# A change to a kernel

A Trainium2 kernel in raw Bass. Each change is traced through the code before it is run; then its result is given, and at the end why.

## The inputs

From the reference program:

~~~python
kernel_name = 'mk_gnn_resnorm_d4_gnn_r16_52db4a'
~~~

The reference program's inputs, by name, type and shape:

~~~text
x: float32 [6250, 64]
src: int32 [200000]
dst: int32 [200000]
edge_attr_32: float32 [200000, 32]
edge_weight: float32 [200000]
L0_gnn_W1: float32 [64, 256]
L0_gnn_al1: float32 [4, 64]
L0_gnn_ar1: float32 [4, 64]
L0_gnn_b1: float32 [4, 64]
L0_gnn_W2: float32 [64, 256]
L0_gnn_al2: float32 [4, 64]
L0_gnn_ar2: float32 [4, 64]
L0_gnn_b2: float32 [4, 64]
L1_gnn_W0: float32 [64, 64]
L1_gnn_b0: float32 [64]
L1_gnn_W1: float32 [64, 64]
L1_gnn_b1: float32 [64]
L1_gnn_W2: float32 [64, 64]
L1_gnn_b2: float32 [64]
L1_gnn_Wf: float32 [256, 64]
L1_gnn_bf: float32 [64]
L3_gnn_W1: float32 [64, 64]
L3_gnn_b1: float32 [64]
L3_gnn_We1: float32 [32, 64]
L3_gnn_be1: float32 [64]
L3_gnn_bias1: float32 [64]
L3_gnn_W2: float32 [64, 64]
L3_gnn_b2: float32 [64]
L3_gnn_We2: float32 [32, 64]
L3_gnn_be2: float32 [64]
L3_gnn_bias2: float32 [64]
L3_gnn_g1: float32 [64]
L3_gnn_beta1: float32 [64]
L3_gnn_g2: float32 [64]
L3_gnn_beta2: float32 [64]
~~~

## The kernel

This version passes the check below. Parts that the changes do not touch are left out, as marked.

~~~python
import numpy as np
import concourse.bass as bass
from concourse import mybir
from contextlib import ExitStack
F32 = mybir.dt.float32
I32 = mybir.dt.int32
F16 = mybir.dt.float16
BF16 = mybir.dt.bfloat16
ALU = mybir.AluOpType
ACT = mybir.ActivationFunctionType
AX = mybir.AxisListType
N = 6250
E = 200000
F = 64
H = 4
ED = 32
P = 128
EC = 1568
EP = P * EC
WN = 10
WG = 5
NG = 5
GN = WN * WG
BN = GN * NG
NT = BN // 2
T = N // NT
B = N // BN
NW = N // WN
NGR = N // GN
CH = 3
CAP = CH * P
WH = H * WN
TW = 3
KEY = 512
REC = 5
XC = F + 1 + H
EF = ED + 2
AGG = F + 1
QC = 1 + 2 * F
GS = 3
OHS = 5
KILO = 1024
TH = T // 2
# ... lines 44 to 49 stand in the diff
BLK = P * BK
# ... lines 51 to 57 stand in the diff
BN_EPS = 1e-05
def build(nc, a):
    ctx = ExitStack()
    with ctx:
        def dram(name, shape, dt=F32):
            return nc.dram_tensor(name, shape, dt, kind="Internal").ap()
        def sem(name):
            return ctx.enter_context(nc.semaphore(name))
        rec_d = dram("rec_d", [EP, REC])
        max_d = dram("max_d", [1, NW * WH])
# ... lines 68 to 71 left out
        adj_w_d = dram("adj_w_d", [NGR, P, 2, 2, TH, GN], F16)
        adj_c_d = dram("adj_c_d", [NGR, P, T, GN], F16)
# ... lines 74 to 91 left out
        def new(parts, *dims):
            off = top[0]
            top[0] += (int(np.prod(dims)) + 7) // 8 * 8
            return at(off, parts, *dims)
# ... lines 96 to 105 left out
        seg_t = new(EF, N)
        small_off = top[0]
        win_node = new(P, NW)
        win_key = new(P, NW)
# ... lines 110 to 119 left out
        pace_row = new(1, 2, NBLK).bitcast(I32)
# ... lines 121 to 123 left out
        gbias = new(NT, H * F)
        rec_sl = new(P, NG, WG, CH * REC)
        ef_sl = new(P, 3, WG, CH * EF)
# ... lines 127 to 141 stand in the diff
        top_o = new(P, 3, WH)
        ov_agg = new(AGG, WH)
        oh_top = top[0]
# ... lines 145 to 147 left out
        stage_w = new(P, 3, 2 * T * GN // 2).bitcast(F16).rearrange("p s (h l t n) -> p s h l t n", h=2, l=2, n=GN)
        stage_c = new(P, 3, T * GN // 2).bitcast(F16).rearrange("p s (t n) -> p s t n", n=GN)
# ... lines 150 to 158 left out
        part = new(P, EC // 2).bitcast(F16)
        ptrb = new(NT, NW + 1)
        iota_nw = new(NT, NW)
# ... lines 162 to 168 stand in the diff
        itf = new(NT, 4, 5)
        iti = new(NT, 4, 5).bitcast(I32)
        ptr_i = new(NT, 5).bitcast(I32)
# ... lines 172 to 186 left out
        nover, cum, offv = (at(items_off + i * 640, NT, NW) for i in range(3))
# ... lines 188 to 242 left out
        bank = [ctx.enter_context(nc.psum_tensor(f"bank{i}", [P, 512], F32)) for i in range(8)]
        def bc(ap, axis, n):
            v = ap.unsqueeze(axis)
            shape = list(v.shape)
            shape[axis] = n
            return v.to_broadcast(shape)
        S = {}
        def s(name):
            if name not in S:
                S[name] = sem(name)
            return S[name]
        for names in (
            "dve_step hi_evacuated prep_step consts_made pool_const  idx_here msg_ready edges_loaded heads_loaded weights_loaded x_loaded rec_stored "
# ... lines 256 to 262 stand in the diff
            "ov_cleared ov_zeroed ex_loaded ex_psum ex_done cnt_evacuated low_free top_x top_xt top_xb x_hl x_low cv_self cv_psum cv_aggc cv_y cv_ev cv_yT cv_yTc cv_f cv_done bn_sum bn_mean bn_var bn_std "
        ).split():
            s(names)
        rec_loaded = [sem(f"rec_loaded{i}") for i in range(NG)]
        rec_used = [sem(f"rec_used{i}") for i in range(NG)]
        gathered = [sem(f"gathered{i}") for i in range(RING)]
        msg_stored = [sem(f"msg_stored{i}") for i in range(RING)]
        rows_loaded = [sem(f"rows_loaded{i}") for i in range(GS)]
        top_stored = [sem(f"top_stored{i}") for i in range(2)]
# ... lines 272 to 278 stand in the diff
        cv_loaded = [sem(f"cv_loaded{i}") for i in range(NSL)]
        cv_used = [sem(f"cv_used{i}") for i in range(NSL)]
        block = ctx.enter_context(nc.Block())
# ... lines 282 to 285 left out
        def flat(ap):
            k = len(ap.shape) - 1
            if k == 1:
                return ap
            names = "abcde"[:k]
            return ap.rearrange(f"p {' '.join(names)} -> p ({' '.join(names)})")
        def wait_reg(eng, semaphore, value):
            eng.wait_ge(semaphore, value)
            eng.sem_inc(s(f"passed_{'sp' if eng is nc.sync else 'pool'}"), 1)
# ... lines 295 to 312 left out
        def first(b):
            return isinstance(b, int) and b == 0
        PREP = {name: i + 1 for i, name in enumerate(("wgat_cleared", "v_made", "ptr_rows_wanted", "ew_max", "ew_top", "rec_made", "ptr_made", "items_made", "pace_made"))}
        def prep_sync(sp):
# ... lines 317 to 323 left out
            sp.dma_start(rec_d.rearrange("(j p c) f -> p j (c f)", p=P, c=BK), rec_all.rearrange("p (j c) f -> p j (c f)", c=BK)).then_inc(s("rec_stored"), 16)
# ... lines 325 to 345 left out
            sp.dma_start(pace_row, pace_d.unsqueeze(0)).then_inc(s("items_back"), 16)
# ... lines 347 to 367 left out
        def win_sync(sp, layer):
            sp.wait_ge(s("er_stored"), 16 * (layer + 1))
            for b in rounds(sp, B):
                for g in range(NG):
                    wait_reg(sp, rec_used[g], b + layer * B)
                    if g in ADJ[layer]:
                        wait_reg(sp, adj_used[g], b)
                    for w in range(WG):
                        off = sp.value_load(ptr_row[0:1, bass.ds(b * (NG * WG) + g * WG + w, 1)], min_val=0, max_val=EP - CAP)
                        sp.dma_start(rec_sl[:, g, w, :], edge_rows(rec_d, off)).then_inc(rec_loaded[g], 16)
                        if g in ADJ[layer]:
                            sp.dma_start(ef_sl[:, built_before(layer, g), w, :], edge_rows(a["edge_features"], off)).then_inc(adj_loaded[g], 16)
# ... lines 380 to 389 stand in the diff
            sp.wait_ge(s("msg_ready"), NBLK * (layer + 1))
            for g in range(NG):
                sp.wait_ge(win_stored[g], 16 * B * (layer + 1))
            for i in range(2):
                sp.wait_ge(top_stored[i], 16 * (NG_PAR[i] * B) * (layer + 1))
            for i in range(3):
                sp.wait_ge(adj_stored[i], stage_stores(layer + 1, 0, i))
        NG_PAR = ((NG + 1) // 2, NG // 2)
        ADJ = (tuple(range(0, NG, 2)), tuple(range(1, NG, 2)))
        ADJ_BASE = (0, B * len(ADJ[0]))
        def groups_before(layer, b, i):
            return b * len(ADJ[layer]) + (ADJ_BASE[layer] + i)
        def windows_before(layer, b, n):
            return b * (len(ADJ[layer]) * WG) + (ADJ_BASE[layer] * WG + n)
        def built_before(layer, g):
# ... lines 405 to 417 stand in the diff
        def adj_window(d, group, node):
            return d[bass.ds(group, 1), :, :, bass.ds(node, WN)].rearrange("a p t n -> p (a t) n")
        def weight_window(group, node, i):
# ... lines 421 to 423 left out
        def adj_overflow_sync(sp):
            count = sp.value_load(n_items, min_val=0, max_val=NW)
            with sp.If(count > 0):
                sp.wait_ge(s("ov_cleared"), 1)
                with sp.Fori(0, NGR) as group:
                    sp.dma_start(adj_k_d[bass.ds(group, 1), :, :, :].rearrange("a p t n -> p (a t n)"), zeros).then_inc(s("ov_zeroed"), 16)
                sp.wait_ge(s("ov_zeroed"), 16 * NGR)
                with sp.Fori(0, count) as k:
                    off = item(sp, 0, k, EP - CAP)
                    group = item(sp, 2, k, NGR - 1)
                    node = item(sp, 3, k, GN - WN)
                    sp.dma_start(rec_sl[:, 0, 0, :], edge_rows(rec_d, off)).then_inc(s("ov_loaded"), 16)
                    sp.dma_start(ef_sl[:, 0, 0, :], edge_rows(a["edge_features"], off)).then_inc(s("ov_loaded"), 16)
                    for i in range(4):
                        sp.dma_start(ov_w[:, i // 2, i % 2], weight_window(group, node, i)).then_inc(s("ov_loaded"), 16)
                    for d, o in ((adj_c_d, ov_c), (adj_k_d, ov_k)):
                        sp.dma_start(o.rearrange("p (t n) -> p t n", n=WN), adj_window(d, group, node)).then_inc(s("ov_loaded"), 16)
                    sp.wait_ge(s("ov_added"), k + 1)
                    for i in range(4):
                        sp.dma_start(weight_window(group, node, i), ov_w[:, i // 2, i % 2]).then_inc(s("ov_stored"), 16)
                    for d, o in ((adj_c_d, ov_c), (adj_k_d, ov_k)):
                        sp.dma_start(adj_window(d, group, node), o.rearrange("p (t n) -> p t n", n=WN)).then_inc(s("ov_stored"), 16)
                    wait_reg(sp, s("ov_stored"), k * 96 + 96)
        def agg_window(node):
            return agg_d[:, :, bass.ds(node, WN)]
        def win_overflow_sync(sp, layer):
            count = sp.value_load(n_items, min_val=0, max_val=NW)
            with sp.If(count > 0):
                with sp.Fori(0, count) as k:
# ... lines 453 to 455 left out
                    tops = max_d[:, bass.ds(win * WH, WH)]
                    sp.dma_start(rec_sl[:, 0, 0, :], edge_rows(rec_d, off)).then_inc(s("ga_loaded"), 16)
                    sp.dma_start(rows_sl[:, 0, 0].rearrange("p c x -> p (c x)"), edge_rows(msg_d, off)).then_inc(s("ga_loaded"), 16)
                    sp.dma_start(er_sl[:, 0, 0:WN * H], er_d[bass.ds(node, WN), :].rearrange("n h -> (n h)").unsqueeze(0).to_broadcast([P, WN * H])).then_inc(s("ga_loaded"), 16)
                    sp.dma_start(top_o[:, 0, :], tops.to_broadcast([P, WH])).then_inc(s("ga_loaded"), 16)
# ... lines 461 to 556 left out
        def blocks_pool(pool, layer):
            g_ = nc.gpsimd
            uses_before = [layer * len(range(i, NBLK, RING)) for i in range(RING)]
            def store(j, i, uses):
                wait_reg(pool, gathered[i], uses * (16 * BK) + 16 * BK)
                g_.dma_start(msg_d[bass.ds(j * BLK, BLK), :].rearrange("(p k) f -> p (k f)", k=BK), ring[:, i]).then_inc(msg_stored[i], 16)
            def ready(i, uses):
                wait_reg(pool, msg_stored[i], uses * 16 + 16)
# ... lines 565 to 578 stand in the diff
                        store(j - 1, (i - 1) % RING, former)
                    if former is not None and k == 3 * BK // 4:
                        ready((i - 1) % RING, former)
# ... lines 582 to 684 left out
        def items_vector(d):
# ... lines 686 to 717 left out
            d.drain()
            v.tensor_scalar(itf[:, 3, :], itf[:, 3, :], float(WN), None, ALU.mult)
            d.drain()
# ... lines 721 to 735 stand in the diff
            v.tensor_copy(pace_i, pace_f)
            d.drain().then_inc(s("prep_step"), 1)
        def logit_weights_vector(d):
# ... lines 739 to 760 left out
        def one_hots(d, slot, rec, key, c):
            v.tensor_scalar(col_oh[:, slot, c, :], iota_key, key, None, ALU.is_equal)
            v.tensor_scalar(row_oh[:, slot, c, 2, :], iota_lo, rec[:, c * REC + 1:c * REC + 2], None, ALU.is_equal)
# ... lines 764 to 783 stand in the diff
            m = top_e[:, 0:nw * WH].rearrange("p (w k) -> p w k", k=WH)
            lc = [lg[:, 0:nw, c].rearrange("p w h j -> p w (h j)") for c in range(CH)]
            v.scalar_tensor_tensor(m, lc[0], -0.1 * BIG, lc[1], ALU.max, ALU.max)
            d.drain()
# ... lines 788 to 793 stand in the diff
                v.tensor_reduce(top_s[0:k, i:i + 1], topt[0:k, i * P:(i + 1) * P], AX.X, ALU.max)
            d.drain()
            for i in range(-(-nw // TW)):
                k = min(TW, nw - i * TW) * WH
                v.tensor_scalar(diag[0:k, i, 0:k], ident[0:k, 0:k], top_s[0:k, i:i + 1], None, ALU.mult)
            d.drain()
        def weight_parts(d, parts, total):
            whole = total.rearrange("p (h t n) -> p h t n", h=2, n=WN)
            for h in range(2):
                v.tensor_scalar(parts[:, h, 0], whole[:, h], 1.0 / LOW, None, ALU.mult)
            d.drain()
            for h in range(2):
# ... lines 806 to 879 stand in the diff
            with d.If(count > 0):
                for i in range(3):
                    d.wait_ge(adj_stored[i], stage_stores(2, 0, i))
                v.memset(zeros, 0.0)
                d.drain().then_inc(s("ov_cleared"), 1)
                with d.Fori(0, count) as k:
                    win = item(d, 1, k, NW - 1)
# ... lines 887 to 893 stand in the diff
                    for h in range(2):
                        v.scalar_tensor_tensor(whole[:, h], ov_w[:, h, 0], LOW, ov_w[:, h, 1], ALU.mult, ALU.add)
# ... lines 896 to 1163 left out
            d.sem_inc(s("dve_step"), HEAD)
# ... lines 1165 to 1221 left out
        mm = nc.tensor.matmul
        def prep_tensor(pe):
            pe.wait_ge(s("consts_made"), 1)
            pe.wait_ge(s("prep_step"), PREP["ew_max"])
            mm(bank[6][0:1, 0:P], lhsT=ews[:, 3:4], rhs=ident, start=True, stop=True).then_inc(s("top_xt"), 1)
            pe.wait_ge(s("prep_step"), PREP["ew_top"])
            mm(bank[6][:, 256:257], lhsT=ones[0:1, :], rhs=ews[0:1, 2:3], start=True, stop=True).then_inc(s("top_xb"), 1)
            pe.wait_ge(s("xT_loaded"), 16)
            pe.wait_ge(s("prep_step"), PREP["v_made"])
# ... lines 1231 to 1241 stand in the diff
            for c in range(CH):
                last = mm(cb, lhsT=row_oh[:, slot, c, 2, :], rhs=col_oh[:, slot, c, :], start=(c == 0), stop=(c == CH - 1))
            return last
        def top_mms(nw):
            for i in range(-(-nw // TW)):
                k = min(TW, nw - i * TW) * WH
                last = mm(bank[5][0:k, i * P:(i + 1) * P], lhsT=top_e[:, i * TW * WH:i * TW * WH + k], rhs=ident, start=True, stop=True)
            return last
        def diag_mms(nw):
            for i in range(-(-nw // TW)):
                k = min(TW, nw - i * TW) * WH
                last = mm(bank[5][:, 2 * P + i * TW * WH:2 * P + i * TW * WH + k], lhsT=ones[0:k, :], rhs=diag[0:k, i, 0:k], start=True, stop=True)
            return last
        def agg_mms(out, g, w, par):
            for c in range(CH):
                last = mm(out, lhsT=rows_sl[:, g % GS, w, c, 0:AGG], rhs=grh[:, par, w * CH + c, :], start=(c == 0), stop=(c == CH - 1))
# ... lines 1258 to 1301 stand in the diff
            pe.wait_ge(s("seg_evacuated"), NGR)
            count = pe.value_load(n_items, min_val=0, max_val=NW)
            with pe.If(count > 0):
# ... lines 1305 to 1311 stand in the diff
            with pe.If(count > 0):
                with pe.Fori(0, count) as k:
                    kk = ga_base(pe, layer) + k
                    pe.wait_ge(s("ga_top"), kk + 1)
                    top_mms(1).then_inc(s("ga_topt"), 1)
                    pe.wait_ge(s("ga_diag"), kk + 1)
                    diag_mms(1).then_inc(s("ga_topp"), 1)
                    pe.wait_ge(s("ga_exp"), kk + 1)
                    agg_mms(bank[6][0:AGG, 0:WH], 0, 0, 0).then_inc(s("ga_psum"), 1)
# ... lines 1321 to 1368 left out
        def count_mms(out, slot, t, stop=False):
# ... lines 1370 to 1390 left out
        def conv_tensor(pe, n):
# ... lines 1392 to 1417 left out
            for i, u in batches(pe):
                b = i * UNIT + u
                k = b + n * B
                par = u % 2
# ... lines 1422 to 1457 left out
        def batch_norm_tensor(pe, l):
            for i in range(2):
                pe.wait_ge(s("bn_sum"), 2 * l + i + 1)
                mm(bank[6][0:NT, 0:F], lhsT=ones[0:NT, 0:NT], rhs=stat[:, 0, :], start=True, stop=True).then_inc(s("bn_mean"), 1)
# ... lines 1462 to 1479 left out
        act_ = nc.scalar.activation
        def weigh_rows(slot, rec):
            for c in range(CH):
                for i in range(2):
                    last = act_(row_oh[:, slot, c, i, :], row_oh[:, slot, c, 2, :], ACT.Copy, scale=rec[:, c * REC + 2 + i:c * REC + 3 + i])
# ... lines 1485 to 1553 stand in the diff
                with act.Fori(0, count) as k:
                    act.wait_ge(s("ov_onehot"), k + 1)
                    weigh_rows(0, rec_sl[:, 0, 0, :]).then_inc(s("ov_weighted"), 1)
        def win_overflow_scalar(act, layer):
            count = act.value_load(n_items, min_val=0, max_val=NW)
            with act.If(count > 0):
                with act.Fori(0, count) as k:
# ... lines 1561 to 1563 left out
                    act_(grh[:, 0, 0:CH, :], gd[:, 0, 0:CH, :], ACT.Exp).then_inc(s("ga_exp"), 1)
        def gat_scalar(act):
            def transposed(n):
                act.wait_ge(s("gat_hT"), n + 1)
                act_(hT, bank[4][0:F, 0:BN], ACT.Copy).then_inc(s("gat_hTc"), 1)
            for i in rounds(act, B // NG):
                for u in range(NG):
                    n = i * NG + u
                    act.wait_ge(s("gat_y"), n + 1)
                    act_(flat(yt[:, u]), flat(yv[:, u]), ACT.Tanh).then_inc(s("gat_tanh"), 1)
# ... lines 1574 to 1577 left out
        def std_scalar(act):
            std_count[0] += 1
            act.wait_ge(s("ln_var"), std_count[0])
            act_(colm[:, 2, :], colm[:, 1, :], ACT.Sqrt).then_inc(s("ln_std"), 1)
        def per_node_scalar(act):
            act.wait_ge(s("we_made"), 1)
            for b in rounds(act, B):
                act.wait_ge(s("pn_psum"), b)
                act_(segb, seg_t[:, bass.ds(b * BN, BN)], ACT.Copy).then_inc(s("pn_copied"), 1)
        def conv_scalar(act, n):
            def sums(par, k):
                act.wait_ge(s("cv_psum"), k + 1)
                act.wait_ge(s("cv_y"), k)
                act_(aggs, bank[par][:, 0:BN], ACT.Copy, scale=scl[:, n, 1:2]).then_inc(s("cv_aggc"), 1)
            for h in range(2):
                act.wait_ge(s("x_hl"), 2 * n + h + 1)
                t = slice(h * TH, (h + 1) * TH)
                act_(x_two[:, t, :], x_one[:, t, :], ACT.Copy, scale=1.0 / LOW).then_inc(s("x_low"), 1)
# ... lines 1596 to 1665 left out
~~~

## The check

Each version is built for the chip and then run in the instruction-level simulator with its race detector on. The run must end, and the outputs must be finite and agree with the reference within bounds. A version can fail by a data race, a semaphore race, a deadlock, NaN or inf, wrong values, a read of memory that it has not written, or a refusal by the build. The simulator fills memory that was never written with NaN and refuses most reads of bytes that still belong to an earlier tile.

## Change 1, to the kernel above

~~~diff
--- before.py
+++ after.py
@@ -44,6 +44,7 @@
 NSL = 3
 UNIT = 6
 LOW = 2048.0
+TQ = -(-WG * WH // 32)
 EWS = 512.0
 XTOP = 14
 BK = 16
@@ -51,7 +52,10 @@
 NBLK = EP // BLK
 RING = 3
 LEAD = 4
-HEAD = 8
+HEAD = 16
+STEPS = 8
+BQ = 32
+PER_BLOCK = STEPS * NGR // NBLK
 BIG = 1.0e30
 RND = 12582912.0
 LN_EPS = 1e-05
@@ -127,15 +131,19 @@
         rows_top = top[0]
         rows_sl = new(P, GS, WG, CH, XC)
         er_sl = new(P, NG, GN * H)
-        ckey = new(P, WG * CH)
+        ckey = new(P, GS, WG * CH)
         cdl = new(P, WG * CH)
         coh = new(P, GS, WG * CH, WN)
         pen = new(P, WG * CH, WN)
         lg = new(P, WG, CH, H, WN)
-        top_e = new(P, WG * WH)
+        top_e = new(P, TQ * BQ)
+        top_q = new(P, TQ * BQ)
+        top_p = new(P, TQ)
+        top_r = new(BQ, P // BQ, TQ)
+        top_m = new(P, TQ)
+        top_b = new(P, 2, TQ * BQ)
         top_s = new(TW * WH, 2)
         diag = new(TW * WH, 2, TW * WH)
-        top_row = new(1, 2, WG * WH)
         gd = new(P, GS, WG * CH, WH)
         grh = new(P, GS, WG * CH, WH)
         gst = new(AGG, NG, H, GN)
@@ -162,7 +170,6 @@
         onesw = new(NT, NW)
         needf = new(NT, 5)
         need_i = new(NT, 5).bitcast(I32)
-        need_g = new(NBLK, NGR)
         pace_f = new(NBLK, 2)
         pace_i = new(NBLK, 2).bitcast(I32)
         kid = new(NT, 5)
@@ -256,7 +263,7 @@
             "ptr_rows_here ptr_back items_out items_back xT_loaded "
             "wgat_loaded el_psum table_made table_stored er_stored "
             "onehot_made rows_weighted adj_psum adj_evacuated seg_evacuated ov_loaded ov_onehot ov_weighted ov_psum ov_added "
-            "ov_stored top_made top_t diag_made top_psum logits_made exp_made win_psum win_evac "
+            "ov_stored logits_made exp_made win_psum win_evac "
             "ga_loaded ga_top ga_topt ga_diag ga_topp ga_logits ga_exp ga_psum ga_added "
             "ga_stored gat_psum gat_y gat_tanh gat_h gat_hT gat_hTc gat_v gat_xt "
             "gat_done conv_w we_made pn_copied pn_psum pn_evac out_stored ln_var ln_std passed_sp passed_pool "
@@ -272,7 +279,6 @@
         adj_loaded = [sem(f"adj_loaded{i}") for i in range(NG)]
         adj_used = [sem(f"adj_used{i}") for i in range(NG)]
         adj_stored = [sem(f"adj_stored{i}") for i in range(3)]
-        win_used = [sem(f"win_used{i}") for i in range(NG)]
         win_stored = [sem(f"win_stored{i}") for i in range(NG)]
         agg_loaded = [sem(f"agg_loaded{i}") for i in range(NG)]
         agg_used = [sem(f"agg_used{i}") for i in range(NG)]
@@ -380,10 +386,9 @@
                     sp.dma_start(er_sl[:, g, :], er_d[bass.ds(b * BN + g * GN, GN), :].rearrange("n h -> (n h)").unsqueeze(0).to_broadcast([P, GN * H])).then_inc(rec_loaded[g], 16)
                     blocks = sp.value_load(need_row[0:1, bass.ds(b * (NG * WG) + g * WG + WG - 1, 1)], min_val=1, max_val=NBLK)
                     wait_reg(sp, s("msg_ready"), blocks + layer * NBLK)
-                    fg = former_group(g)
-                    used = b + (layer * B + (1 if fg >= 0 else 0))
-                    if not (isinstance(used, int) and used == 0):
-                        wait_reg(sp, win_used[fg % NG], used)
+                    done = b * NG + (NGR * layer + former_group(g) + 1)
+                    if not (isinstance(done, int) and done <= 0):
+                        wait_reg(sp, s("win_psum"), done)
                     for w in range(WG):
                         off = sp.value_load(ptr_row[0:1, bass.ds(b * (NG * WG) + g * WG + w, 1)], min_val=0, max_val=EP - CAP)
                         sp.dma_start(rows_sl[:, g % GS, w].rearrange("p c x -> p (c x)"), edge_rows(msg_d, off)).then_inc(rows_loaded[g % GS], 16)
@@ -405,13 +410,31 @@
             return sum(1 for x in ADJ[layer] if x < g)
         def built_through(layer, g):
             return built_before(layer, g + 1) if g >= 0 else built_before(layer, g + 1 + NG) - len(ADJ[layer])
+        def per_group(layer):
+            return len(ADJ[layer]) * WG // NG
+        def cycle(layer):
+            return len(ADJ[layer]) * WG
+        def steps_of(layer, g):
+            return range(per_group(layer) * g, per_group(layer) * (g + 1))
+        def owner(layer, n):
+            return ADJ[layer][(n % cycle(layer)) // WG], n % WG
+        def step_group(layer, x, w):
+            return (built_before(layer, x) * WG + w) // per_group(layer)
+        def keys_due(layer, g):
+            return [x for x in range(NG) if g == (min(x, step_group(layer, x, 0)) if x in ADJ[layer] else x)]
+        def records_done(layer, g):
+            return [x for x in range(NG) if g == (max(x, step_group(layer, x, WG - 1)) if x in ADJ[layer] else x)]
+        def pair(n):
+            return ((bank[0], bank[1]), (bank[2], bank[3]), (bank[5], bank[7]))[n % 3]
+        seg_sum = bank[4][0:EF, 0:GN]
+        agg_sum = bank[6][0:AGG, 0:WG * WH]
+        def none_before(b, n):
+            return isinstance(b, int) and b == 0 and n < 0
         def former_group(g):
             return next(x for x in range(g - 1, g - NG - 1, -1) if (x % NG) % GS == g % GS)
         def wait_some(eng, semaphore, value):
             if not (isinstance(value, int) and value <= 0):
                 eng.wait_ge(semaphore, value)
-        def ahead(layer, g):
-            return g - 1 not in ADJ[layer] and g in ADJ[layer] and g > 0
         def stage_stores(layer, b, slot):
             return b * 32 + 32 * sum(B for l in range(layer) if slot < len(ADJ[l]))
         LOADS = 16 * (WG + 1)
@@ -565,14 +588,14 @@
                 pool.sem_inc(s("msg_ready"), 1)
             def block(j, i, uses, former):
                 if not isinstance(j, int) or j >= RING or layer:
-                    place = pool.value_load(pace_row[0:1, layer, bass.ds(j, 1)], min_val=1, max_val=HEAD + 2 * NGR * WG)
+                    place = pool.value_load(pace_row[0:1, layer, bass.ds(j, 1)], min_val=1, max_val=HEAD + 2 * NGR * STEPS + PER_BLOCK)
                 else:
                     place = None
                 g_.tensor_copy(idx_cur[:, i], row_idx[:, bass.ds(j * BK, BK)]).then_inc(s("idx_here"), 1)
                 wait_reg(pool, s("idx_here"), j + (layer * NBLK + 1))
                 for k in range(BK):
-                    if place is not None and k % 4 == 0:
-                        wait_reg(pool, s("dve_step"), place + k // 4)
+                    if place is not None and k % 2 == 0:
+                        wait_reg(pool, s("dve_step"), place + k * PER_BLOCK // BK)
                     g_.indirect_dma_start(ring[:, i, k * XC:(k + 1) * XC], None, table_d, bass.IndirectOffsetOnAxis(
                         ap=idx_cur[:, i, k:k + 1], axis=0)).then_inc(gathered[i], 16)
                     if former is not None and k == BK // 4:
@@ -721,15 +744,16 @@
             v.tensor_copy(iti, itf)
             d.drain().then_inc(s("prep_step"), 1)
         def pace_vector(d):
-            ends = ptrb[0:NBLK, 0:NW].rearrange("p (g w) -> p g w", w=WG)[:, :, WG - 1]
-            v.tensor_scalar(need_g, ends, float(CAP - 1), None, ALU.add)
+            v.tensor_scalar(offv[0:NBLK], ptrb[0:NBLK, 0:NW], float(CAP - 1 + BLK), None, ALU.add)
             v.tensor_scalar(pace_f[:, 1:2], kid[0:NBLK, 0:1], float(BLK), None, ALU.mult)
             d.drain()
-            v.tensor_scalar(offv[0:NBLK, 0:NGR], need_g, pace_f[:, 1:2], None, ALU.is_lt, ALU.add, accum_out=pace_f[:, 0:1])
-            d.drain()
-            v.tensor_scalar(pace_f[:, 1:2], pace_f[:, 0:1], float(WG), float(WG * (NGR - LEAD) + HEAD), ALU.mult, ALU.add)
-            d.drain()
-            v.tensor_scalar(pace_f[:, 0:1], pace_f[:, 0:1], float(WG), float(HEAD - LEAD * WG), ALU.mult, ALU.add)
+            v.tensor_scalar(cum[0:NBLK], offv[0:NBLK], pace_f[:, 1:2], None, ALU.is_lt, ALU.add, accum_out=pace_f[:, 0:1])
+            d.drain()
+            scale = float(STEPS) / WG
+            behind = PER_BLOCK - STEPS * LEAD + HEAD
+            v.tensor_scalar(pace_f[:, 1:2], pace_f[:, 0:1], scale, float(STEPS * NGR + behind), ALU.mult, ALU.add)
+            d.drain()
+            v.tensor_scalar(pace_f[:, 0:1], pace_f[:, 0:1], scale, float(behind), ALU.mult, ALU.add)
             d.drain()
             v.tensor_scalar(pace_f[:, 0:1], pace_f[:, 0:1], 1.0, None, ALU.max)
             d.drain()
@@ -764,20 +788,24 @@
         def keys(d, par, recs, wk, wn, nw):
             r = recs.rearrange("p w (c r) -> p w c r", r=REC)
             n = nw * CH
-            v.tensor_tensor(ckey[:, 0:n].rearrange("p (w c) -> p w c", c=CH), r[:, :, :, 0], bc(wk, 2, CH), ALU.subtract)
+            v.tensor_tensor(ckey[:, par, 0:n].rearrange("p (w c) -> p w c", c=CH), r[:, :, :, 0], bc(wk, 2, CH), ALU.subtract)
             v.tensor_tensor(cdl[:, 0:n].rearrange("p (w c) -> p w c", c=CH), r[:, :, :, 4], bc(wn, 2, CH), ALU.subtract)
             d.drain()
             v.tensor_tensor(coh[:, par, 0:n, :], bc(cdl[:, 0:n], 2, WN), bc(iota_wn, 1, n), ALU.is_equal)
-        def logits(d, par, rows, er, nw):
+        def paced(d, step):
+            drained = d.drain()
+            if step:
+                drained.then_inc(s("dve_step"), step)
+        def logits(d, par, rows, er, nw, step=0):
             n = nw * CH
             e = er.rearrange("p (w j h) -> p w h j", j=WN, h=H)
             for c in range(CH):
                 v.tensor_tensor(lg[:, 0:nw, c], bc(rows[:, :, c, F + 1:XC], 3, WN), e, ALU.add)
-            d.drain()
+            paced(d, step)
             v.tensor_scalar(pen[:, 0:n, :], coh[:, par, 0:n, :], 1.0, BIG, ALU.subtract, ALU.mult)
             z = lg[:, 0:nw].rearrange("p w c h j -> p (w c h j)")
             v.scalar_tensor_tensor(z, z, 0.2, z, ALU.mult, ALU.max)
-            d.drain()
+            paced(d, step)
             zz = lg[:, 0:nw].rearrange("p w c h j -> p (w c) h j")
             v.tensor_tensor(zz, zz, bc(pen[:, 0:n, :], 2, H), ALU.add)
             d.drain()
@@ -788,6 +816,18 @@
             for c in range(2, CH):
                 v.tensor_tensor(m, m, lc[c], ALU.max)
                 d.drain()
+        def tops(d, out):
+            v.transpose(top_q, top_e)
+            d.drain()
+            v.tensor_reduce(top_p, top_q.rearrange("p (c i) -> p c i", i=BQ), AX.X, ALU.max)
+            d.drain()
+            for q in range(P // BQ):
+                v.tensor_copy(top_r[:, q, :], top_p[q * BQ:(q + 1) * BQ, :])
+            d.drain()
+            for q in range(P // BQ):
+                v.tensor_reduce(top_m[q * BQ:(q + 1) * BQ, :], top_r.rearrange("p q c -> p c q"), AX.X, ALU.max)
+            d.drain()
+            v.transpose(out.rearrange("p (c i) -> p c i", i=BQ), bc(top_m, 2, BQ))
         def diagonals(d, nw, topt):
             for i in range(-(-nw // TW)):
                 k = min(TW, nw - i * TW) * WH
@@ -806,74 +846,60 @@
                 v.scalar_tensor_tensor(parts[:, h, 1], parts[:, h, 0], -LOW, whole[:, h], ALU.mult, ALU.add)
         def win_vector(d, layer):
             ng = NG * B * layer
-            def low_part(b, g, w):
-                if g not in ADJ[layer]:
+            def low_part(b, n):
+                if none_before(b, n):
                     return
-                slot = built_before(layer, g)
-                n = slot * WG + w
+                g, w = owner(layer, n)
                 d.wait_ge(s("hi_evacuated"), windows_before(layer, b, n + 1))
-                parts = stage_w[:, slot, :, :, :, w * WN:(w + 1) * WN]
-                whole = bank[2 * (n % 2)][:, 0:T * WN].rearrange("p (h t n) -> p h t n", h=2, n=WN)
+                parts = stage_w[:, built_before(layer, g), :, :, :, w * WN:(w + 1) * WN]
+                whole = pair(n % cycle(layer))[0][:, 0:T * WN].rearrange("p (h t n) -> p h t n", h=2, n=WN)
                 for h in range(2):
                     last = v.scalar_tensor_tensor(parts[:, h, 1], parts[:, h, 0], -LOW, whole[:, h], ALU.mult, ALU.add)
                 last.then_inc(s("adj_evacuated"), 1)
+            def adjacency(b, n):
+                g, w = owner(layer, n)
+                wait_some(d, s("adj_psum"), windows_before(layer, b, n - (OHS - 1)))
+                for c in range(CH):
+                    one_hots(d, n % OHS, rec_sl[:, g, w, :], ckey[:, g % GS, w * CH + c:w * CH + c + 1], c)
+                d.drain().then_inc(s("onehot_made"), 1)
+            if layer == 0:
+                v.memset(top_e[:, WG * WH:TQ * BQ], 0.0)
             for b in rounds(d, B):
                 for g in range(NG):
                     par = g % 2
-                    n1 = b * NG + (ng + g + 1)
-                    def adjacency(w, g=g):
-                        if g not in ADJ[layer]:
-                            return
-                        n = built_before(layer, g) * WG + w
-                        wait_some(d, s("adj_psum"), windows_before(layer, b, n - (OHS - 1)))
-                        for c in range(CH):
-                            one_hots(d, n % OHS, rec_sl[:, g, w, :], ckey[:, w * CH + c:w * CH + c + 1], c)
-                        d.drain().then_inc(s("onehot_made"), 1)
-                    def start(g):
-                        d.wait_ge(rec_loaded[g], b * LOADS + LOADS * (layer * B + 1))
-                        wait_some(d, s("adj_psum"), windows_before(layer, b, built_through(layer, former_group(g)) * WG))
-                        w0 = b * (NG * WG) + g * WG
-                        keys(d, g % GS, rec_sl[:, g], win_key[:, bass.ds(w0, WG)], win_node[:, bass.ds(w0, WG)], WG)
+                    todo = list(steps_of(layer, g))
+                    for x in keys_due(layer, g):
+                        d.wait_ge(rec_loaded[x], b * LOADS + LOADS * (layer * B + 1))
+                        wait_some(d, s("adj_psum"), windows_before(layer, b, built_through(layer, former_group(x)) * WG))
+                        w0 = b * (NG * WG) + x * WG
+                        keys(d, x % GS, rec_sl[:, x], win_key[:, bass.ds(w0, WG)], win_node[:, bass.ds(w0, WG)], WG)
                         d.drain()
-                        adjacency(0, g)
-                        adjacency(1, g)
-                    if not ahead(layer, g):
-                        start(g)
+                    adjacency(b, todo[0])
                     d.sem_inc(s("dve_step"), 1)
-                    if not (first(b) and g == 0):
-                        low_part(b if g else b - 1, (g - 1) % NG, WG - 2)
-                        low_part(b if g else b - 1, (g - 1) % NG, WG - 1)
+                    low_part(b, todo[0] - 2)
                     slot_users = len(range(g % GS, NG, GS))
                     d.wait_ge(rows_loaded[g % GS], b * (16 * WG * slot_users) + 16 * WG * (layer * B * slot_users + g // GS + 1))
-                    logits(d, g % GS, rows_sl[:, g % GS], er_sl[:, g], WG)
-                    d.drain().then_inc(s("top_made"), 1)
-                    d.sem_inc(s("dve_step"), 1)
-                    if ahead(layer, g + 1):
-                        start(g + 1)
-                    adjacency(2)
-                    d.sem_inc(s("dve_step"), 1)
-                    d.wait_ge(s("top_t"), n1)
-                    diagonals(d, WG, bank[5])
-                    d.drain().then_inc(s("diag_made"), 1)
-                    low_part(b, g, 0)
-                    d.sem_inc(s("dve_step"), 1)
-                    adjacency(3)
-                    d.wait_ge(s("top_psum"), n1)
+                    logits(d, g % GS, rows_sl[:, g % GS], er_sl[:, g], WG, step=1)
                     former = (g + 1) // 2 if par == 0 else g // 2
                     d.wait_ge(top_stored[par], b * (16 * NG_PAR[par]) + 16 * (NG_PAR[par] * B * layer + former))
+                    tops(d, top_b[:, par])
+                    paced(d, 1)
                     wait_some(d, s("exp_made"), b * NG + (ng + former_group(g) + 1))
-                    tp = bank[5][:, 2 * P:2 * P + WG * WH]
-                    v.tensor_copy(top_row[:, par, :], tp[0:1])
                     v.tensor_tensor(gd[:, g % GS].rearrange("p (w c) k -> p w c k", c=CH), lg.rearrange("p w c h j -> p w c (h j)"),
-                                    bc(tp.rearrange("p (w k) -> p w k", k=WH), 2, CH), ALU.subtract)
+                                    bc(top_b[:, par, 0:WG * WH].rearrange("p (w k) -> p w k", k=WH), 2, CH), ALU.subtract)
                     d.drain().then_inc(s("logits_made"), 1)
-                    adjacency(4)
-                    d.sem_inc(rec_used[g], 1)
-                    d.sem_inc(s("dve_step"), 1)
-                    low_part(b, g, 1)
-                    low_part(b, g, 2)
-            low_part(B - 1, NG - 1, WG - 2)
-            low_part(B - 1, NG - 1, WG - 1)
+                    for n in todo[1:]:
+                        adjacency(b, n)
+                        d.sem_inc(s("dve_step"), 1)
+                        low_part(b, n - 2)
+                        if n == todo[1]:
+                            d.sem_inc(s("dve_step"), 1)
+                    for x in records_done(layer, g):
+                        d.sem_inc(rec_used[x], 1)
+                    if STEPS - 4 - len(todo):
+                        d.sem_inc(s("dve_step"), STEPS - 4 - len(todo))
+            for n in (cycle(layer) - 2, cycle(layer) - 1):
+                low_part(B - 1, n)
         def adj_overflow_vector(d):
             d.wait_ge(s("seg_evacuated"), NGR)
             count = d.value_load(n_items, min_val=0, max_val=NW)
@@ -887,7 +913,7 @@
                     d.wait_ge(s("ov_loaded"), k * 128 + 128)
                     keys(d, 0, rec_sl[:, 0, 0:1], win_key[:, bass.ds(win, 1)], win_node[:, bass.ds(win, 1)], 1)
                     for c in range(CH):
-                        one_hots(d, 0, rec_sl[:, 0, 0, :], ckey[:, c:c + 1], c)
+                        one_hots(d, 0, rec_sl[:, 0, 0, :], ckey[:, 0, c:c + 1], c)
                     d.drain().then_inc(s("ov_onehot"), 1)
                     d.wait_ge(s("ov_psum"), k + 1)
                     whole = ov_sw.rearrange("p (h t n) -> p h t n", h=2, n=WN)
@@ -1231,11 +1257,11 @@
             for t in range(T):
                 last = mm(bank[7][0:NT, t * 2 * H:(t + 1) * 2 * H], lhsT=xT_sb[:, t * NT:(t + 1) * NT], rhs=vw[:, 0, :], start=True, stop=True)
             last.then_inc(s("el_psum"), 1)
-        def adj_window_mms(slot, ef_slot, w, wb, cb, seg, oh, seg_done=None):
+        def seg_mms(out, ef_slot, w, oh):
             for c in range(CH):
-                last = mm(seg, lhsT=ef_sl[:, ef_slot, w, c * EF:(c + 1) * EF], rhs=oh[:, c, :], start=(c == 0), stop=(c == CH - 1))
-            if seg_done is not None:
-                last.then_inc(seg_done, 1)
+                last = mm(out, lhsT=ef_sl[:, ef_slot, w, c * EF:(c + 1) * EF], rhs=oh[:, c, :], start=(c == 0), stop=(c == CH - 1))
+            return last
+        def adj_window_mms(slot, wb, cb):
             for c in range(CH):
                 for i in range(2):
                     mm(wb, lhsT=row_oh[:, slot, c, i, :], rhs=col_oh[:, slot, c, :], start=(c == 0 and i == 0), stop=(c == CH - 1 and i == 1))
@@ -1258,44 +1284,37 @@
             return last
         def win_tensor(pe, layer):
             ng = NG * B * layer
-            def aggregate(n, g):
+            def aggregate(b, g):
+                n = b * NG + (ng + g)
                 pe.wait_ge(s("exp_made"), n + 1)
-                pe.wait_ge(s("win_evac"), n)
+                wait_some(pe, s("win_evac"), n)
                 for w in range(WG):
-                    last = agg_mms(bank[6][0:AGG, w * WH:(w + 1) * WH], g, w, g % GS)
+                    last = agg_mms(agg_sum[:, w * WH:(w + 1) * WH], g, w, g % GS)
                 last.then_inc(s("win_psum"), 1)
+            def adjacency(b, n):
+                g, w = owner(layer, n)
+                i = built_before(layer, g)
+                if w == WG - 1:
+                    pe.wait_ge(adj_loaded[g], b * (16 * WG) + 16 * WG)
+                    pe.wait_ge(s("seg_evacuated"), groups_before(layer, b, i))
+                pe.wait_ge(s("adj_evacuated"), windows_before(layer, b, max(0, n - 2)))
+                pe.wait_ge(s("cnt_evacuated"), windows_before(layer, b, max(0, n - 2)))
+                pe.wait_ge(s("onehot_made"), windows_before(layer, b, n + 1))
+                pe.wait_ge(s("rows_weighted"), windows_before(layer, b, n + 1))
+                wb, cb = pair(n)
+                if w == WG - 1:
+                    for k in range(WG):
+                        last = seg_mms(seg_sum[:, k * WN:(k + 1) * WN], i, k, coh[:, g % GS, k * CH:(k + 1) * CH, :])
+                    last.then_inc(adj_used[g], 1)
+                adj_window_mms(n % OHS, wb[:, 0:T * WN], cb[:, 0:T * WN]).then_inc(s("adj_psum"), 1)
             for b in rounds(pe, B):
                 for g in range(NG):
-                    n1 = b * NG + (ng + g + 1)
-                    def adjacency(w):
-                        if g not in ADJ[layer]:
-                            return
-                        i = built_before(layer, g)
-                        n = i * WG + w
-                        if w == 0:
-                            pe.wait_ge(adj_loaded[g], b * (16 * WG) + 16 * WG)
-                            pe.wait_ge(s("seg_evacuated"), groups_before(layer, b, max(0, i - 1)))
-                        pe.wait_ge(s("adj_evacuated"), windows_before(layer, b, max(0, n - 1)))
-                        pe.wait_ge(s("cnt_evacuated"), windows_before(layer, b, max(0, n - 1)))
-                        pe.wait_ge(s("onehot_made"), windows_before(layer, b, n + 1))
-                        pe.wait_ge(s("rows_weighted"), windows_before(layer, b, n + 1))
-                        pair = 2 * (n % 2)
-                        seg_bank = bank[4 if i % 2 == 0 else 7]
-                        adj_window_mms(n % OHS, i, w, bank[pair][:, 0:T * WN], bank[pair + 1][:, 0:T * WN],
-                                       seg_bank[0:EF, w * WN:(w + 1) * WN], coh[:, g % GS, w * CH:(w + 1) * CH, :],
-                                       adj_used[g] if w == WG - 1 else None).then_inc(s("adj_psum"), 1)
-                    if not (isinstance(b, int) and g == 0):
-                        aggregate(n1 - 2, (g - 1) % NG)
-                    adjacency(0)
-                    pe.wait_ge(s("top_made"), n1)
-                    top_mms(WG).then_inc(s("top_t"), 1)
-                    adjacency(1)
-                    adjacency(2)
-                    pe.wait_ge(s("diag_made"), n1)
-                    diag_mms(WG).then_inc(s("top_psum"), 1)
-                    adjacency(3)
-                    adjacency(4)
-            aggregate(ng + NGR - 1, NG - 1)
+                    todo = list(steps_of(layer, g))
+                    adjacency(b, todo[0])
+                    aggregate(b, g)
+                    for n in todo[1:]:
+                        adjacency(b, n)
+            pe.wait_ge(s("adj_evacuated"), windows_before(layer, B, 0))
         def adj_overflow_tensor(pe):
             pe.wait_ge(s("adj_evacuated"), NW)
             pe.wait_ge(s("cnt_evacuated"), NW)
@@ -1305,7 +1324,8 @@
                 with pe.Fori(0, count) as k:
                     pe.wait_ge(s("ov_loaded"), k * 128 + 128)
                     pe.wait_ge(s("ov_weighted"), k + 1)
-                    adj_window_mms(0, 0, 0, bank[0][:, 0:T * WN], bank[1][:, 0:T * WN], bank[4][0:EF, 0:WN], coh[:, 0, 0:CH, :]).then_inc(s("ov_psum"), 1)
+                    seg_mms(bank[4][0:EF, 0:WN], 0, 0, coh[:, 0, 0:CH, :])
+                    adj_window_mms(0, bank[0][:, 0:T * WN], bank[1][:, 0:T * WN]).then_inc(s("ov_psum"), 1)
         def win_overflow_tensor(pe, layer):
             pe.wait_ge(s("win_evac"), NGR * (layer + 1))
             count = pe.value_load(n_items, min_val=0, max_val=NW)
@@ -1485,69 +1505,63 @@
             return last
         def win_scalar(act, layer):
             ng = NG * B * layer
-            def evacuate(b, g, w):
-                if g not in ADJ[layer]:
+            def weigh(b, n):
+                g, w = owner(layer, n)
+                act.wait_ge(s("onehot_made"), windows_before(layer, b, n + 1))
+                weigh_rows(n % OHS, rec_sl[:, g, w, :]).then_inc(s("rows_weighted"), 1)
+            def evacuate(b, n):
+                if none_before(b, n):
                     return
+                g, w = owner(layer, n)
                 slot = built_before(layer, g)
-                n = slot * WG + w
+                wb, cb = pair(n % cycle(layer))
+                if w == 0:
+                    act.wait_ge(adj_stored[slot], stage_stores(layer, b, slot))
                 act.wait_ge(s("adj_psum"), windows_before(layer, b, n + 1))
-                act_(stage_w[:, slot, :, 0, :, w * WN:(w + 1) * WN], bank[2 * (n % 2)][:, 0:T * WN].rearrange("p (h t n) -> p h t n", h=2, n=WN), ACT.Copy, scale=1.0 / LOW).then_inc(s("hi_evacuated"), 1)
-                act_(stage_c[:, slot, :, w * WN:(w + 1) * WN], bank[2 * (n % 2) + 1][:, 0:T * WN].rearrange("p (t n) -> p t n", n=WN), ACT.Copy).then_inc(s("cnt_evacuated"), 1)
+                act_(stage_w[:, slot, :, 0, :, w * WN:(w + 1) * WN], wb[:, 0:T * WN].rearrange("p (h t n) -> p h t n", h=2, n=WN), ACT.Copy, scale=1.0 / LOW).then_inc(s("hi_evacuated"), 1)
+                act_(stage_c[:, slot, :, w * WN:(w + 1) * WN], cb[:, 0:T * WN].rearrange("p (t n) -> p t n", n=WN), ACT.Copy).then_inc(s("cnt_evacuated"), 1)
+                if w == WG - 1:
+                    group = (b if n >= 0 else b - 1) * NG + g
+                    act_(seg_t[:, bass.ds(group * GN, GN)], seg_sum, ACT.Copy).then_inc(s("seg_evacuated"), 1)
+            def store(b, n):
+                if none_before(b, n) or n % WG != WG - 1:
+                    return
+                g, w = owner(layer, n)
+                slot = built_before(layer, g)
+                group = (b if n >= 0 else b - 1) * NG + g
+                act.wait_ge(s("cnt_evacuated"), windows_before(layer, b, n + 1))
+                act.dma_start(adj_c_d[bass.ds(group, 1), :, :, :].rearrange("a p t n -> p (a t n)"), flat(stage_c[:, slot])).then_inc(adj_stored[slot], 16)
+                act.wait_ge(s("adj_evacuated"), windows_before(layer, b, n + 1))
+                act.dma_start(adj_w_d[bass.ds(group, 1), :, :, :, :, :].rearrange("a p h l t n -> p (a h l t n)"), flat(stage_w[:, slot])).then_inc(adj_stored[slot], 16)
             def finish(b, g):
                 group = b * NG + g
-                n1 = group + (ng + 1)
-                if g in ADJ[layer]:
-                    slot = built_before(layer, g)
-                    evacuate(b, g, WG - 1)
-                    act_(seg_t[:, bass.ds(group * GN, GN)], bank[4 if slot % 2 == 0 else 7][0:EF, 0:GN], ACT.Copy).then_inc(s("seg_evacuated"), 1)
                 act.wait_ge(win_stored[g], b * 16 + 16 * B * layer)
-                act.wait_ge(s("win_psum"), n1)
-                act_(gst[:, g].rearrange("p h (w j) -> p w h j", j=WN), bank[6][0:AGG, 0:WG * WH].rearrange("p (w h j) -> p w h j", w=WG, h=H), ACT.Copy).then_inc(s("win_evac"), 1)
-                act.wait_ge(s("win_evac"), n1)
-                act.sem_inc(win_used[g], 1)
+                act.wait_ge(s("win_psum"), group + (ng + 1))
+                act_(gst[:, g].rearrange("p h (w j) -> p w h j", j=WN), agg_sum.rearrange("p (w h j) -> p w h j", w=WG, h=H), ACT.Copy).then_inc(s("win_evac"), 1)
+                act.wait_ge(s("win_evac"), group + (ng + 1))
                 act.dma_start(agg_d[:, :, bass.ds(group * GN, GN)], gst[:, g]).then_inc(win_stored[g], 16)
-            def store(b, g):
-                group = b * NG + g
-                if g in ADJ[layer]:
-                    slot = built_before(layer, g)
-                    act.wait_ge(s("cnt_evacuated"), windows_before(layer, b, (slot + 1) * WG))
-                    act.dma_start(adj_c_d[bass.ds(group, 1), :, :, :].rearrange("a p t n -> p (a t n)"), flat(stage_c[:, slot])).then_inc(adj_stored[slot], 16)
-                    act.wait_ge(s("adj_evacuated"), windows_before(layer, b, (slot + 1) * WG))
-                    act.dma_start(adj_w_d[bass.ds(group, 1), :, :, :, :, :].rearrange("a p h l t n -> p (a h l t n)"), flat(stage_w[:, slot])).then_inc(adj_stored[slot], 16)
             for b in rounds(act, B):
                 for g in range(NG):
-                    n1 = b * NG + (ng + g + 1)
-                    def weigh(w, g=g):
-                        if g not in ADJ[layer]:
-                            return
-                        n = built_before(layer, g) * WG + w
-                        act.wait_ge(s("onehot_made"), windows_before(layer, b, n + 1))
-                        weigh_rows(n % OHS, rec_sl[:, g, w, :]).then_inc(s("rows_weighted"), 1)
-                    if not ahead(layer, g):
-                        weigh(0)
-                    if not (isinstance(b, int) and g == 0):
+                    todo = list(steps_of(layer, g))
+                    weigh(b, todo[0])
+                    evacuate(b, todo[0] - 2)
+                    store(b, todo[0] - 3)
+                    if not (first(b) and g == 0):
                         finish(b if g else b - 1, (g - 1) % NG)
-                    if g in ADJ[layer]:
-                        slot = built_before(layer, g)
-                        act.wait_ge(adj_stored[slot], stage_stores(layer, b, slot))
-                    weigh(1)
-                    weigh(2)
-                    if not (isinstance(b, int) and g == 0):
-                        store(b if g else b - 1, (g - 1) % NG)
-                    evacuate(b, g, 0)
-                    weigh(3)
-                    evacuate(b, g, 1)
-                    weigh(4)
-                    evacuate(b, g, 2)
-                    if ahead(layer, g + 1):
-                        weigh(0, g + 1)
-                    act.wait_ge(s("logits_made"), n1)
+                    act.wait_ge(s("logits_made"), b * NG + (ng + g + 1))
                     wait_some(act, s("win_psum"), b * NG + (ng + former_group(g) + 1))
                     act_(flat(grh[:, g % GS]), flat(gd[:, g % GS]), ACT.Exp).then_inc(s("exp_made"), 1)
-                    act.dma_start(max_d[:, bass.ds((b * NG + g) * (WG * WH), WG * WH)], top_row[:, g % 2, :]).then_inc(top_stored[g % 2], 16)
-                    evacuate(b, g, 3)
+                    act.dma_start(max_d[:, bass.ds((b * NG + g) * (WG * WH), WG * WH)], top_b[0:1, g % 2, 0:WG * WH]).then_inc(top_stored[g % 2], 16)
+                    for n in todo[1:]:
+                        weigh(b, n)
+                        evacuate(b, n - 2)
+                        store(b, n - 3)
+            store(B - 1, cycle(layer) - 3)
+            evacuate(B - 1, cycle(layer) - 2)
+            store(B - 1, cycle(layer) - 2)
+            evacuate(B - 1, cycle(layer) - 1)
+            store(B - 1, cycle(layer) - 1)
             finish(B - 1, NG - 1)
-            store(B - 1, NG - 1)
         def adj_overflow_scalar(act):
             count = act.value_load(n_items, min_val=0, max_val=NW)
             with act.If(count > 0):
~~~

### Trace

1. Hunks in order.
- Constants: `TQ` = ceil(200/32) = 7, `HEAD` 16, `STEPS` 8, `BQ` 32, `PER_BLOCK` = 8·125//NBLK. With `BLK` = 2048, NBLK is presumably 200704/2048 = 98, giving 10.
- SBUF: `ckey` gets a GS axis; `top_e` 224 wide; new `top_q`, `top_p`, `top_r`, `top_m`, `top_b`; `top_row`, `need_g` removed.
- Semaphores `top_made top_t diag_made top_psum`, `win_used` removed; the sync queue waits on `win_psum`.
- Helpers `steps_of`, `owner`, `keys_due`, `records_done`, `pair` (banks 0/1, 2/3, 5/7), `seg_sum` (bank 4), `agg_sum` (bank 6).
- Pool pacing and `pace_vector` rescaled.
- `keys`, `logits`, new `tops`; `win_vector`, `win_tensor`, `win_scalar` rewritten; overflow call split into `seg_mms` and `adj_window_mms`.

2. Schedule tables. Layer 0: ADJ (0,2,4), 3 steps per group, cycle 15, divisible by 3. `keys_due`: x0→g0, x1→g1, x2→min(2,5//3=1)=g1, x3→g3, x4→min(4,10//3=3)=g3. `records_done`: x0→g1, x1→g1, x2→g3, x3→g3, x4→g4. Layer 1: ADJ (1,3), 2 steps per group, cycle 10. Keys: x0,x1→g0; x2,x3→g2; x4→g4. Records: x0→g0, x1,x2→g2, x3,x4→g4. `former_group`: g0→-2, g1→-1, g2→-3, g3→0, g4→1.

3. `ckey` and `coh` slots on VectorE. Layer 0, g3: keys for x3 write slot 0 and x4 slot 1. Step 9 reads slot 2 (x2); `coh` slot 1 of x1 was last read in `logits` at g1. Layer 1, g2: x3 writes slot 0, last read at g0; step 4 reads slot 1. At g4, x4 writes slot 1; steps 8, 9 read slot 0. No live slot is overwritten on this engine.

4. `coh` against `seg_mms` on TensorE. Layer 0, x3 overwrites slot 0 after `adj_psum` ≥ `built_through(0,0)*WG` = 5, and the seg matmuls of x0 precede step 4's counted matmul. The Trainium skill, PSUM — Partial Sum Buffer, states that matmuls start and complete in program order. Layer 1: x4 waits for `built_through(1,1)`·5 = 5 windows; x0 of the next round, `former_group` -2, waits for (2−2)·5 = all windows of the previous round. Both close.

5. Bank pairs, layer 0. Step n uses `pair(n)` and waits `adj_evacuated`, `cnt_evacuated` ≥ base + max(0,n−2). The previous user is n−3. For n=0 the wait is base+0, all earlier windows, which is stronger than needed. For n=14, pair 2, previous step 11, count 12 = 14−2. Closed.

6. Bank pairs, layer 1. Cycle 10: step 9 uses pair 0 and step 0 of the next round uses pair 0 too. `max(0, n - 2)` = 0 makes step 0 wait for all 10 windows of round b−1 evacuated, so the bank is safe. Can that wait be met? Window 9 of b−1 is evacuated on ScalarE by `evacuate(b, n - 2)` with n=1, i.e. −1, in `todo[1:]` of g0. It is preceded in that group by `act.wait_ge(s("logits_made"), ...)`, by `wait_some(win_psum, former)`, and by `weigh(b, 1)`. None of these needs TensorE's step 0 of round b: `win_psum` for former −2 belongs to the earlier round, and `finish(b-1, 4)` needs `aggregate(b-1,4)`, already issued.

7. The VectorE side of that wait. Order at g0: `adjacency(b,0)`, `low_part(b,-2)`, wait `rows_loaded`, logits, tops, gd, `adjacency(b,1)` (waits `adj_psum` base−3), `low_part(b,-1)` (waits `hi_evacuated` base+0). `low_part(b,-2)` needs `evacuate(b,-2)`, after `weigh(b,0)`, which needs the one-hots just made. `rows_loaded` for g0 needs `win_psum` done = b·5−1 (b−1,g3). `top_stored[0]` needs the store of (b−1,g4). None needs step 0 on TensorE. The same holds in layer 0. Progress is possible, only delayed.

8. `store`. `store(b, todo[0]-3)` at g0 is n=−3: −3 % 5 = 2, return. In `todo[1:]`, n−3 = −2 (3), then in layer 0 −1 (4): stores group 4 of b−1, after `evacuate(b,0)`. That evacuate, w=0, slot 0, waits `adj_stored[0]` ≥ 32b; slot 0 was stored at n=4 of b−1. Layer 0 step 10: `evacuate` waits `adj_stored[2]` ≥ 32b, met by `store(b,-1)` earlier in the round. Layer 1: n=−1 is stored at g1, `todo[0]-3` = −1; `evacuate(b,5)` comes later. The tails cover 12/13/14 and 7/8/9. In-loop stores reach cycle−4, so each store happens once. Before the DMA, waits on `cnt_evacuated` and `adj_evacuated` cover both writers. `low_part` writes `stage_w` after `hi_evacuated`, which follows the `adj_stored` wait.

9. Bank 4. `seg_mms` at step 4 waits `seg_evacuated` ≥ groups before, b·3+0; the copy for b−1's last group is in `evacuate(b,-1)`, reachable by step 7. Step 9 needs the copy in `evacuate(b,4)` at n=6, which needs `adj_psum` of step 4. Closed. Bank 6: `aggregate` waits `win_evac` ≥ n, and `finish(g-1)` precedes the Exp.

10. `rec_sl` release. The ScalarE reads `rec_sl` in `weigh_rows` as `scale`. `d.sem_inc(rec_used[x], 1)` is on VectorE. Layer 0, x4 at g4: the last `adjacency(b,14)`, then `low_part(b,12)` waits `hi_evacuated` ≥ 13, incremented by `evacuate(b,12)`, which ScalarE issues after `weigh(b,14)`. The old code released right after `adjacency(4)` with no such wait, so lines not printed may settle this otherwise; here the release follows a later ScalarE instruction's completion. x0 at g1: step 5 follows, covered likewise. Layer 1 x1 at g2, x3 at g4 follow the same pattern. `er_sl` of x is read in logits at g=x ≤ release group, drained.

11. `rows_sl` refill now waits `win_psum` ≥ former+1; the aggregate follows `exp_made`, which follows `logits_made`, so the VectorE read is covered too.

12. `tops`. `top_e` columns 200..223 are cleared at layer 0; drains follow. The lines between logits' max and `tops` end in `d.drain()`. The 32×32 block transpose gives `top_q[q·32+i, c·32+j]` = `top_e[q·32+j, c·32+i]`; reduce gives the quadrant max of column c·32+i; `top_r` gathers quadrants; `top_m` holds the full max on every quadrant; the final transpose of the broadcast puts column max c·32+i at free index c·32+i on all partitions. Values are right. Partition starts are multiples of 32, one input each. Whether the build accepts a stride-0 3-D transpose input, the Trainium skill does not say. Whether layer 1 finds the padding intact depends on unprinted aliasing above `rows_top`. `top_b` slot reuse waits `top_stored[par]`; the DMA follows `logits_made`.

13. `dve_step` per group: layer 0: 1+2+1+2+1+(8−4−3=1) = 8. Layer 1: `todo[1:]` one step with the extra: 1+2+1+1+1+2 = 8. Pacing: block j waits place = 1.6·count + (10−32+16 = −6), plus up to 14·10//16 = 8, where count is the windows with ptr+383+2048 < j·2048, all served by blocks ≤ j−2. Block j is marked ready inside block j+1 at k=12, needing 1.6·count(j+1) −6+7. A group G needing block j has its last window outside count(j+1), so count ≤ 5G+4, need ≤ 8G+7.4? That window has ptr+383 ≥ j·2048, so the excluded windows include all with ptr+383 ≥ j·2048; count(j+1) can reach 5G+4, asking up to 8G+7, while VectorE stands at 8G+1 plus an offset whose place is unprinted: `d.sem_inc(s("dve_step"), HEAD)`. If HEAD=16 comes first, VectorE holds 8G+17, enough. Layer 1 adds 1000 on both sides.

14. Tail: TensorE waits `adj_evacuated` ≥ `windows_before(layer, B, 0)`, 375 then 625, met by the tail `low_part`s. Bank 7's earlier `el_psum` use and bank 5's overflow use rest on unprinted waits; the tail wait guards bank 5 for `top_mms`, except the count bank 7.

15. Weighing. No printed line gives a certain fault. The riskiest accesses are the pair-0 reuse across layer-1 rounds, closed by `max(0, n - 2)`, and the new transposes, whose acceptance is unknown. Sequencer-issued `rec_used` increments and the padding are lesser risks. A pass is forecast, with a race or build refusal next most likely.

Verdict before the run: it passes the check (chance of passing: 57 in 100).

### Result

The version passed the check. It also gave the right result on a Trainium2 chip.

## Why change 1 passed

A near version failed with a data race:

~~~text
PsumBankConflict: PSUM bank conflict (core 0): Activation READ(bank4) and the earlier PE WRITE(bank4) both use PSUM bank 4, partitions 0-31, and nothing orders them: the earlier instruction is PE instruction #145 and engine Activation is only synchronized with PE instructions through #142.
Prior Instruction I-14214 :  PE Matmult out=[dt.float32@bank4_set+256:[[512, 34], [1, 10]]] in=[dt.float32@arena_set+27568:[[53000, 128], [1, 10]], dt.float32@arena_set+22114:[[53000, 128], [1, 34]]] start_tensor_calc=False stop_tensor_calc=True tile_size=(128, 64) tile_position=(0, 0) 
[cut]
~~~

From that version to this one (the hunks that bear on the fault; 3 others are left out):

~~~diff
--- before.py
+++ after.py
@@ -427,8 +427,6 @@
         def pair(n):
             return ((bank[0], bank[1]), (bank[2], bank[3]), (bank[5], bank[7]))[n % 3]
-        def seg_sum(i):
-            return bank[4][0:EF, (i % 2) * 256:(i % 2) * 256 + GN]
-        def agg_sum(g):
-            return bank[6][0:AGG, (g % 2) * 256:(g % 2) * 256 + WG * WH]
+        seg_sum = bank[4][0:EF, 0:GN]
+        agg_sum = bank[6][0:AGG, 0:WG * WH]
         def none_before(b, n):
             return isinstance(b, int) and b == 0 and n < 0
@@ -1260,9 +1258,9 @@
                 last = mm(bank[7][0:NT, t * 2 * H:(t + 1) * 2 * H], lhsT=xT_sb[:, t * NT:(t + 1) * NT], rhs=vw[:, 0, :], start=True, stop=True)
             last.then_inc(s("el_psum"), 1)
-        def adj_window_mms(slot, ef_slot, w, wb, cb, seg, oh, seg_done=None):
+        def seg_mms(out, ef_slot, w, oh):
             for c in range(CH):
-                last = mm(seg, lhsT=ef_sl[:, ef_slot, w, c * EF:(c + 1) * EF], rhs=oh[:, c, :], start=(c == 0), stop=(c == CH - 1))
-            if seg_done is not None:
-                last.then_inc(seg_done, 1)
+                last = mm(out, lhsT=ef_sl[:, ef_slot, w, c * EF:(c + 1) * EF], rhs=oh[:, c, :], start=(c == 0), stop=(c == CH - 1))
+            return last
+        def adj_window_mms(slot, wb, cb):
             for c in range(CH):
                 for i in range(2):
@@ -1290,14 +1288,14 @@
                 n = b * NG + (ng + g)
                 pe.wait_ge(s("exp_made"), n + 1)
-                wait_some(pe, s("win_evac"), n - 1)
+                wait_some(pe, s("win_evac"), n)
                 for w in range(WG):
-                    last = agg_mms(agg_sum(g)[:, w * WH:(w + 1) * WH], g, w, g % GS)
+                    last = agg_mms(agg_sum[:, w * WH:(w + 1) * WH], g, w, g % GS)
                 last.then_inc(s("win_psum"), 1)
             def adjacency(b, n):
                 g, w = owner(layer, n)
                 i = built_before(layer, g)
-                if w == 0:
+                if w == WG - 1:
                     pe.wait_ge(adj_loaded[g], b * (16 * WG) + 16 * WG)
-                    pe.wait_ge(s("seg_evacuated"), groups_before(layer, b, max(0, i - 1)))
+                    pe.wait_ge(s("seg_evacuated"), groups_before(layer, b, i))
                 pe.wait_ge(s("adj_evacuated"), windows_before(layer, b, max(0, n - 2)))
                 pe.wait_ge(s("cnt_evacuated"), windows_before(layer, b, max(0, n - 2)))
@@ -1305,7 +1303,9 @@
                 pe.wait_ge(s("rows_weighted"), windows_before(layer, b, n + 1))
                 wb, cb = pair(n)
-                adj_window_mms(n % OHS, i, w, wb[:, 0:T * WN], cb[:, 0:T * WN],
-                               seg_sum(i)[:, w * WN:(w + 1) * WN], coh[:, g % GS, w * CH:(w + 1) * CH, :],
-                               adj_used[g] if w == WG - 1 else None).then_inc(s("adj_psum"), 1)
+                if w == WG - 1:
+                    for k in range(WG):
+                        last = seg_mms(seg_sum[:, k * WN:(k + 1) * WN], i, k, coh[:, g % GS, k * CH:(k + 1) * CH, :])
+                    last.then_inc(adj_used[g], 1)
+                adj_window_mms(n % OHS, wb[:, 0:T * WN], cb[:, 0:T * WN]).then_inc(s("adj_psum"), 1)
             for b in rounds(pe, B):
                 for g in range(NG):
@@ -1522,5 +1523,5 @@
                 if w == WG - 1:
                     group = (b if n >= 0 else b - 1) * NG + g
-                    act_(seg_t[:, bass.ds(group * GN, GN)], seg_sum(slot), ACT.Copy).then_inc(s("seg_evacuated"), 1)
+                    act_(seg_t[:, bass.ds(group * GN, GN)], seg_sum, ACT.Copy).then_inc(s("seg_evacuated"), 1)
             def store(b, n):
                 if none_before(b, n) or n % WG != WG - 1:
~~~

Bank 4 is the weak place. The deciding rule is from the Trainium skill, "PSUM — Partial Sum Buffer": two engines on one bank × quadrant collide even on disjoint columns. The message applies the same rule.

The near version put `seg_sum(i)` at column 0 or 256 of bank 4, wrote it on every step, and waited for `groups_before(layer, b, max(0, i - 1))`. The kernel before change 1 had that wait too, but alternated banks 4 and 7.

The write at `bank4_set+256`, 34 × 10 with stop set, is likely the last seg matmul of step 5 in layer 0 (`i` = 1, `w` = 0). The read is likely the `seg_t` copy in `evacuate(b, 4)`, which waits only for `adj_psum` ≥ 5. The printed matmuls fit: 52 + 5·12 + 2·15 = 142 through step 4, and three more reach #145.

Here all `seg_mms` of a group run under `if w == WG - 1:`, behind `pe.wait_ge(s("seg_evacuated"), groups_before(layer, b, i))`. After step 4, bank 4 is next written at step 9, once the copy has completed. The copy's `adj_psum` wait is met by a matmul issued after those writes, and matmuls complete in program order. The near version on a chip: not run.

The trace in hindsight. The forecast was right. Step 9 decided it with the `seg_evacuated` wait, though it did not state the bank × quadrant rule, and step 15 ranked pair-0 reuse as riskier than bank 4. 

Step 10 looked to "lines not printed"; the printed `wait_reg(sp, adj_used[g], b)` closes that risk, since `adj_used` follows the `rows_weighted` wait. Step 13 guessed where `d.sem_inc(s("dve_step"), HEAD)` stands; steps 12 and 14 rested on left-out aliasing and waits.

The check settles that the build accepts both transposes and that padding, pacing and banks 5 and 7 raised nothing; the chip run gave right values for these inputs.

To carry over. When a change folds two alternating PSUM banks into one, check that each matmul into that bank waits for the latest other-engine read of the same bank × quadrant, whatever the columns. By itself, a wait that lags one group is safe only while the banks or the quadrants differ.
